# A change to a kernel

A Trainium2 kernel in raw Bass. Each change is traced through the code before it is run; then its result is given, and at the end why.

## The inputs

From the reference program:

~~~python
kernel_name = 'mk_decoder_postln_d4_seqx_r4_11e1e7'
~~~

The reference program's inputs, by name, type and shape:

~~~text
x: float32 [2, 1024, 256]
ctx_1024: float32 [2, 77, 256]
mask_S2_ik0: int32 [77]
mask_BxS2_bf0: bool [2, 77]
mask_Bx1xSxS2_ik1: int32 [2, 1, 1024, 77]
L0_attn_w_i: float32 [256]
L0_attn_w_f: float32 [256]
L0_attn_w_h: float32 [256]
L0_xattn_qkv_w: float32 [768, 256]
L0_xattn_proj_w: float32 [256, 256]
L0_xattn_proj_b: float32 [256]
L0_ffn_W_exp: float32 [256, 1024]
L0_ffn_b_exp: float32 [1024]
L0_ffn_up_weights: float32 [10, 512, 2, 2]
L0_ffn_up_bias: float32 [1024]
L0_ffn_down_weights: float32 [10, 512, 2, 2]
L0_ffn_W_con: float32 [1024, 256]
L0_ffn_b_con: float32 [256]
L0_ffn_down_bias: float32 [256]
L1_attn_Wq: float32 [256, 256]
L1_attn_bq: float32 [256]
L1_attn_Wk: float32 [256, 256]
L1_attn_bk: float32 [256]
L1_attn_Wv: float32 [256, 256]
L1_attn_bv: float32 [256]
L1_attn_Wo: float32 [256, 256]
L1_attn_bo: float32 [256]
L1_xattn_Wq: float32 [256, 256]
L1_xattn_Wk: float32 [256, 256]
L1_xattn_Wv: float32 [256, 256]
L1_xattn_Wo: float32 [256, 256]
L1_ffn_Wr: float32 [256, 8]
L1_ffn_Wg: float32 [8, 256, 512]
L1_ffn_Wu: float32 [8, 256, 512]
L1_ffn_Wd: float32 [8, 512, 256]
L1_ffn_Sg: float32 [256, 512]
L1_ffn_Su: float32 [256, 512]
L1_ffn_Sd: float32 [512, 256]
L2_attn_Wq: float32 [16, 16]
L2_attn_Wk: float32 [16, 16]
L2_attn_Wv: float32 [16, 16]
L2_attn_W_out: float32 [256, 256]
L2_attn_b_out: float32 [256]
L2_xattn_Wq: float32 [256, 64]
L2_xattn_bq: float32 [64]
L2_xattn_Wk: float32 [256, 64]
L2_xattn_bk: float32 [64]
L2_ffn_gate_W: float32 [256, 8]
L2_ffn_W1: float32 [8, 256, 128]
L2_ffn_b1: float32 [8, 128]
L2_ffn_W2: float32 [8, 128, 256]
L2_ffn_b2: float32 [8, 256]
L2_ffn_Ws1: float32 [256, 128]
L2_ffn_bs1: float32 [128]
L2_ffn_Ws2: float32 [128, 256]
L2_ffn_bs2: float32 [256]
L2_ffn_route_scale: float32 []
L3_attn_Wq: float32 [256, 256]
L3_attn_Wk: float32 [256, 256]
L3_attn_Wv: float32 [256, 256]
L3_attn_Wo: float32 [256, 256]
L3_xattn_Wq: float32 [256, 256]
L3_xattn_Wk: float32 [256, 256]
L3_xattn_Wv: float32 [256, 256]
L3_xattn_Wo: float32 [256, 256]
L3_ffn_router_w: float32 [256, 16]
L3_ffn_router_b: float32 [16]
L3_ffn_w1: float32 [16, 256, 512]
L3_ffn_b1: float32 [16, 512]
L3_ffn_w2: float32 [16, 512, 256]
L3_ffn_b2: float32 [16, 256]
~~~

## The kernel

This version passes the check below. Parts that the changes do not touch are left out, as marked.

~~~python
from contextlib import ExitStack
import concourse.bass as bass
from concourse import mybir
F32 = mybir.dt.float32
F32R = mybir.dt.float32r
BF16 = mybir.dt.bfloat16
I32 = mybir.dt.int32
U8 = mybir.dt.uint8
U32 = mybir.dt.uint32
ALU = mybir.AluOpType
ACT = mybir.ActivationFunctionType
AX = mybir.AxisListType
P = 128
D = 256
KT = D // P
NB = 2
S = 1024
T = NB * S
NT = T // P
CH = 512
NCH = T // CH
M = 77
H = 16
HD = D // H
HU = 4
NU = H // HU
# ... lines 27 to 39 left out
def sems(nc, names):
    return named(**{n: nc.alloc_semaphore(f"{n}_{tag()}") for n in names.split()})
def sbuf(nc, st, name, shape, dt=F32):
    return st.enter_context(nc.sbuf_tensor(f"{name}_{tag()}", shape, dt))
def psum(nc, st, name, shape, dt=F32):
    return st.enter_context(nc.psum_tensor(f"{name}_{tag()}", shape, dt))
def over(ap, n):
    return ap.unsqueeze(1).broadcast_to([ap.shape[0], n, ap.shape[1]])
# ... lines 48 to 104 left out
def row_norm(nc, env, products, rows=None, kept=True, ahead=None, masks=None):
    RING = 6
    TRING = 2
    LAG = 5
# ... lines 109 to 218 left out
NS = 10
# ... lines 220 to 232 left out
def down_stages(nc, dram, down, first, n):
# ... lines 234 to 242 left out
    def run(pool):
        if first == 0:
            pool.wait_ge(s.down_loaded, 16)
        done = 0
        for i in range(n):
            pool.wait_ge(coef_ready[i % 2], 16 * (i // 2 + 1))
            done = butterfly_stage(pool, down.w[:, :, :], down.tmp[:, :, :], down.coef[:, i % 2], 2 ** (NS - 1 - first - i),
                                   s.d_step, done)
    return load, run
def min_gru(nc, env, dram, beside):
    with ExitStack() as st:
# ... lines 254 to 265 left out
        with nc.Block() as block:
            items = [(k, b) for k in range(KT) for b in range(NB)]
# ... lines 268 to 347 left out
def wide_cross(nc, env, dram, beside):
    scale = float(32 ** -0.5)
    NK = NB * M
    HT = NT // NB
    with ExitStack() as st:
# ... lines 353 to 358 left out
        keep = sbuf(nc, st, "keep", [M, 1])
# ... lines 360 to 369 left out
        with ExitStack() as inner:
# ... lines 371 to 390 left out
            def _(pe):
# ... lines 392 to 409 left out
                for b in range(NB):
                    if b:
                        pe.wait_ge(s.sub_done, b)
                    for t in range(HT):
                        tok = (b * HT + t) * P
# ... lines 415 to 477 left out
        def proj(pe, t, out, kept):
            b, half, j = t // J // 2, t // J % 2, t % J
            for k in range(KT):
                mm = pe.matmul(out, o[:, b * HT + KT * j + k, half * P:(half + 1) * P], projT[:, k, :], start=(k == 0), stop=False,
                               skip_group_check=True)
            return mm
        row_norm(nc, env, proj, rows=rows, kept=False)
def butterfly_ffn(nc, env, dram, down, ahead):
    F = FF
    NF = F // P
    with ExitStack() as st:
# ... lines 489 to 496 left out
        with ExitStack() as inner:
# ... lines 498 to 503 left out
            s = sems(nc, "up_loaded row_loaded coef_u0 coef_u1 coef_u2 u_step b_step con_ready con_kept bias_ready bias_kept side_bias x_hi_done "
# ... lines 505 to 522 left out
            def _(act):
                act.activation(x_hi[:, :, :], env.xT[:, :, :], ACT.Copy).then_inc(s.x_hi_done, 1)
# ... lines 525 to 529 left out
            def _(dve):
# ... lines 531 to 536 left out
                dve.tensor_tensor(x_lo[:, :, :], env.xT[:, :, :], x_hi[:, :, :].bitcast(F32), ALU.subtract).then_inc(s.split, 1)
                dve.wait_ge(s.up_hi_done, 1)
                dve.tensor_tensor(up_lo[:, :, :], up_w[:, :, :], up_hi[:, :, :].bitcast(F32), ALU.subtract).then_inc(s.split, 1)
                dve.wait_ge(s.con_hi_done, 1)
                dve.tensor_tensor(con_lo[:, :, :], con_ps[:, :, :], con_hi[:, :, :].bitcast(F32), ALU.subtract).then_inc(s.split, 1)
                dve.wait_ge(s.side_bias, 48)
                dve.wait_ge(s.bias_ready, 1)
                dve.tensor_tensor(up_b[:, :], bias_ps[:, :], bias2[:, 0:NF], ALU.add).then_inc(s.bias_kept, 1)
                dve.tensor_tensor(y_bias[:, :], bias2[:, NF:NF + KT], bias2[:, NF + KT:], ALU.add).then_inc(s.bias_kept, 1)
# ... lines 546 to 553 left out
            def _(pe):
# ... lines 555 to 561 left out
                mm.then_inc(s.bias_ready, 1)
        TC = CH // P
        y = env.x[:, :, :].rearrange("p t (k n) -> p t k n", k=KT)
        with ExitStack() as inner:
# ... lines 566 to 568 left out
            s = sems(nc, "hid_ready gelu_done hi_done lo_done y_ready y_kept")
# ... lines 570 to 606 left out
            def _(dve):
                for n in range(NCH + 1):
                    for f in range(NF if n < NCH else 0):
# ... lines 610 to 615 left out
                        dve.tensor_tensor(hid_lo[:, n % 2, f, :], lift[:, i % 4, :], hid_hi[:, n % 2, f, :].bitcast(F32),
                                          ALU.subtract).then_inc(s.lo_done, 1)
                    if n:
                        dve.wait_ge(s.y_ready, n)
                        for k in range(KT):
                            add = dve.tensor_scalar(y[:, (n - 1) * TC:n * TC, k, :], y_ps[:, (n - 1) % 2, k].rearrange("p (t n) -> p t n", n=P),
                                                    y_bias[:, k:k + 1], None, ALU.add)
                        add.then_inc(s.y_kept, 1)
        row_norm(nc, env, turned(env, lambda k, t: y[:, t, k, :]), kept=False, ahead=ahead)
def steps_of(kind, half):
    lo, hi = half * CH, (half + 1) * CH
# ... lines 627 to 630 left out
    if kind == "window":
        tiles = [(j, max(lo, j * P), min(hi, j * P + WINQ)) for j in range(S // P)]
        return [t for t in tiles if t[1] < t[2]]
    return [(0, lo, hi)]
def self_steps(kind):
    if kind == "window":
        packs = (((0, 0, 192), (1, 128, 320)), ((2, 256, 448), (3, 384, 512)),
                 ((3, 512, 576), (4, 512, 704), (5, 640, 832)), ((6, 768, 960), (7, 896, 1024)))
    else:
        packs = [(step,) for half in range(S // CH) for step in steps_of(kind, half)]
    return [[(j, lo, hi, sum(h - l for _, l, h in pack[:i])) for i, (j, lo, hi) in enumerate(pack)] for pack in packs]
def self_chunks(kind):
    if kind == "window":
        return [[(t, max(0, t * P - WIN), (t + 1) * P, t % 2 * WINQ) for t in (n, n + 1)] for n in range(0, S // P, 2)]
    out = []
    for half in range(S // CH):
        tiles = range(half * CH // P, (half + 1) * CH // P)
        ends = {t: S if kind == "full" else (t + 1) * P for t in tiles}
# ... lines 649 to 651 left out
def stacked_attention(nc, env, dram, kind, scale, w_count, ahead=None):
    TL = S // P
    HALVES = S // CH
    TH = TL // HALVES
    RING = 3
    SLOTS = 3
    PROBS = 3
    LAG = 2
    steps, chunks = self_steps(kind), self_chunks(kind)
    nS, nC = len(steps), len(chunks)
    units = [(b, u) for b in range(NB) for u in range(NU)]
    N = len(units)
    NS, NC = N * nS, N * nC
    LEAD = 10
# ... lines 666 to 671 stand in the diff
    opens = [i == 0 or half_of[i] != half_of[i - 1] for i in range(nS)]
# ... lines 673 to 688 stand in the diff
        return [i // nC * HALVES + chunk_half[i % nC] for i in spots
                if i % nC == nC - 1 or chunk_half[i % nC] != chunk_half[i % nC + 1]]
    entries, holders, taken = {}, [], [0, 0]
    def enter(key, by_dve):
# ... lines 693 to 699 stand in the diff
            enter(("piece", c, a), 1)
        for n in turns_due(c):
            enter(("turn", n), 1)
        for item in projections_due(c):
            enter(item, int(item[0] == "values" and biased))
    def masked_sides(step):
        j, lo, hi, _ = steps[step % nS][0]
        return [(1, 0, 0, P)] if kind == "causal" and lo == j * P else []
    cleaned_by = [0]
    for step in range(NS):
        cleaned_by.append(cleaned_by[-1] + len(masked_sides(step)))
    with ExitStack() as st:
        wo = sbuf(nc, st, "wo", [P, KT, D])
        bo = sbuf(nc, st, "bo", [P, D]) if "bo" in dram else None
        o = sbuf(nc, st, "o", [P, KT, T])
        with ExitStack() as inner:
# ... lines 716 to 722 stand in the diff
            prob = sbuf(nc, inner, "prob", [P, PROBS, HU, CH])
            cmax = sbuf(nc, inner, "cmax", [P, HU, TL, NP])
            negc = sbuf(nc, inner, "negc", [P, 2, HU, TH])
            crow = sbuf(nc, inner, "crow", [HU * TH, 2, P], F32R)
# ... lines 727 to 733 stand in the diff
            acc = psum(nc, inner, "acc", [P, CH])
            block = inner.enter_context(nc.Block())
            c_loaded = (s.c_loaded0, s.c_loaded1)
# ... lines 737 to 743 stand in the diff
                return ring[:, entries[key][0] % RING, :]
            def filled(key):
                return entries[key][1] + 1
            def freed(e):
                by_dve, count = holders[e]
# ... lines 749 to 784 stand in the diff
                for g in range(N):
                    if g + 1 < N:
                        stack(g + 1)
                    for half in range(HALVES):
                        n = g * HALVES + half
                        sp.wait_ge(*freed_of(("turn", n)))
                        for p in range(2):
                            sp.dma_start(qst[HP:P:64, g % SLOTS, p, half * CH:(half + 1) * CH].bitcast(F32),
                                         crow[2 * TH * p:2 * TH * (p + 1), n % 2, :].bitcast(F32)).then_inc(c_loaded[half], 16)
                sp.wait_ge(s.wo_loaded, 16 * (1 + (bo is not None)))
            @block.gpsimd
            def _(pool):
                def divide(step):
                    g, half = step // nS, half_of[step % nS]
                    hc, u = g * HALVES + half, units[g][1]
                    blocks = byq[:, :].rearrange("p (n r) -> p n r", r=2 * HD)
                    to = pair[:, half, :].rearrange("p (n r) -> p n r", r=2 * HD)[:, :, u % 2 * HD:(u % 2 + 1) * HD]
                    pool.wait_ge(s.inverted, hc + 1)
                    if g >= 2:
# ... lines 804 to 815 stand in the diff
                            split(item)
# ... lines 817 to 829 stand in the diff
                pool.memset(v[:, :, :, :, HD:HD + 1], 1.0).then_inc(s.ones_ready, 1)
                pool.memset(v[:, :, :, :, HD + 1:], 0.0).then_inc(s.ones_ready, 1)
                for c in range(LEAD):
                    splits_due(c)
                if bo is not None:
                    pool.wait_ge(s.wo_loaded, 32)
                for step in range(NS + LAG + 1):
                    if closing(step - LAG - 1):
                        divide(step - LAG - 1)
                    if step >= NS:
                        continue
                    for i, (sign, base, c0, c1) in enumerate(masked_sides(step)):
                        if i:
                            pool.wait_ge(s.cleaned, cleaned_by[step] + i)
                        else:
                            pool.wait_ge(s.exp_done, 2 * (step + 1))
                        to = prob[:, step % PROBS, :, c0:c1]
                        pool.affine_select(out=to, in_=to, compare_op=ALU.is_ge, fill=0.0, base=base,
                                           pattern=[[0, HU], [sign, c1 - c0]], channel_multiplier=-sign).then_inc(s.cleaned, 1)
                    if bo is not None and step % nS in (nS // 3, nS // 2):
                        t = 2 * (step // nS) + (step % nS == nS // 2)
                        pool.tensor_tensor(env.x[:, t, :], env.x[:, t, :], bo[:, :], ALU.add)
                    if step + LEAD < NC:
                        splits_due(step + LEAD)
            @block.tensor
            def _(pe):
                def room(key):
# ... lines 857 to 870 stand in the diff
                    key = ("values", k, x)
# ... lines 872 to 879 stand in the diff
                    mm.then_inc(s.dve_filled if biased else s.act_filled, 1)
                def group(step, p, c):
                    pack = steps[step % nS] if step is not None else []
                    chunk = chunks[c % nC] if c is not None else []
                    if pack:
                        g = step // nS
                        if step:
                            pe.wait_ge(s.exp_done, 2 * (step - 1) + p + 1)
                        if p == 0 and opens[step % nS]:
                            pe.wait_ge(c_loaded[half_of[step % nS]], 32 * (g + 1))
                    if chunk:
                        gm = c // nC
# ... lines 892 to 898 stand in the diff
                        j, lo, hi, _ = pack[0]
                        rows = slice(64 * side, 64 * (side + 1))
                        mm = pe.matmul(st_ps[:, p, side, 0:hi - lo], kst[rows, g % SLOTS, p, j * P:(j + 1) * P], qst[rows, g % SLOTS, p, lo:hi],
                                       start=True, stop=True, skip_group_check=True)
                        if side:
                            mm.then_inc(s.s_ready, 1)
                    for side in range(2 if chunk else 0):
                        key = ("piece", c, 2 * (1 - p) + side)
                        room(key)
                        rows = slice(64 * side, 64 * side + HP)
                        mm = pe.matmul(spot(key)[:, 0:k1 - k0], qst[rows, gm % SLOTS, 1 - p, t * P:(t + 1) * P],
                                       kst[rows, gm % SLOTS, 1 - p, k0:k1], start=True, stop=(not masked), skip_group_check=True)
                        if not masked:
                            mm.then_inc(s.dve_filled, 1)
                    for side in range(2 if chunk and masked else 0):
                        to = spot(("piece", c, 2 * (1 - p) + side))
                        pe.matmul(to[:, k1 - k0 - P:k1 - k0], env.identb[:, :], env.causal_qk[:, :], start=False, stop=True,
                                  skip_group_check=True).then_inc(s.dve_filled, 1)
                def extras(c):
                    for n in turns_due(c):
                        key = ("turn", n)
                        room(key)
                        pe.wait_ge(s.neg_ready, n + 1)
                        pe.transpose(spot(key)[0:HU * TH, 0:P], negc[:, n % 2].rearrange("p a t -> p (a t)"), env.ident[:, :])\
                          .then_inc(s.dve_filled, 1)
                    for what, g, x in projections_due(c):
                        if what == "values":
# ... lines 926 to 952 stand in the diff
                        group(None, p, c)
                    extras(c)
                pe.wait_ge(s.ones_ready, 2)
                for step in range(NS):
# ... lines 957 to 991 stand in the diff
                        if what != "values":
                            keep(what, g, x)
# ... lines 994 to 1001 stand in the diff
                    n = steps[step % nS][-1]
                    n = n[3] + n[2] - n[1]
                    for p in range(2):
                        if step >= PROBS:
                            act.wait_ge(s.av_done, step - PROBS + 1)
                        act.wait_ge(s.s_ready, 2 * step + p + 1)
                        act.activation(prob[:, step % PROBS, 2 * p:2 * p + 2, 0:n], st_ps[:, p, :, 0:n], ACT.Exp, scale=scale)\
                           .then_inc(s.exp_done, 1)
# ... lines 1010 to 1012 left out
            def _(dve):
                def pieces(c, heads):
                    g, i = divmod(c, nC)
                    for a in heads:
                        key = ("piece", c, a)
                        dve.wait_ge(s.dve_filled, filled(key))
                        if g:
                            dve.wait_ge(s.neg_ready, (g - 1) * HALVES + chunk_half[i] + 1)
                        t, k0, k1, _ = chunks[i][0]
                        dve.tensor_reduce(cmax[:, a, t:t + 1, k0 // CH], spot(key)[:, 0:k1 - k0], AX.X, ALU.max)\
                           .then_inc(s.dve_freed, 1)
                def keep_values(k, x):
                    key = ("values", k, x)
                    m = units[2 * k][1] // 2
# ... lines 1027 to 1034 stand in the diff
                    half = n % HALVES
                    dve.wait_ge(*freed_of(("piece", c, 1)))
                    dve.tensor_reduce(negc[:, n % 2], cmax[:, :, half * TH:(half + 1) * TH, :], AX.X, ALU.max, negate=True)\
                       .then_inc(s.neg_ready, 1)
                def extras(c):
                    if c % nC == nC - 1 or chunk_half[c % nC] != chunk_half[c % nC + 1]:
                        negate(c)
                    for n in turns_due(c):
                        key = ("turn", n)
                        dve.wait_ge(s.dve_filled, filled(key))
                        if n >= 2:
                            dve.wait_ge(c_loaded[n % 2], 32 * (n // 2))
                        dve.tensor_copy(crow[:, n % 2, :], spot(key)[0:HU * TH, 0:P]).then_inc(s.dve_freed, 1)
                    for what, b, x in projections_due(c):
                        if what == "values" and biased:
                            keep_values(b, x)
                def turned(step):
                    hc = step // nS * HALVES + half_of[step % nS]
                    dve.wait_ge(s.av_done, step + 1)
                    if hc:
                        dve.wait_ge(s.divided, hc)
                    dve.transpose(byq[:, :], acc[:, :]).then_inc(s.turned, 1)
                    dve.wait_ge(s.turned, hc + 1)
                    dve.reciprocal(inv[:, :], byq[:, :].rearrange("p (n r) -> p n r", r=2 * HD)[:, :, HD]).then_inc(s.inverted, 1)
                def put(step):
                    g, half = step // nS, half_of[step % nS]
                    b, u = units[g]
# ... lines 1062 to 1064 left out
                for slot in range(SLOTS):
                    dve.memset(kst[:, slot, :, :].bitcast(F32), 1.0).then_inc(s.k_cleared, 1)
                dve.wait_ge(s.max_cleared, 1)
                if biased:
                    dve.wait_ge(s.bv_loaded, 16)
# ... lines 1070 to 1084 left out
        def project(pe, t, out, kept):
            for g in range(KT):
                mm = pe.matmul(out, o[:, g, t * P:(t + 1) * P], wo[:, g, :], start=(g == 0), stop=(g == KT - 1), skip_group_check=True)
            return mm
        row_norm(nc, env, project, ahead=ahead)
def self_attention(nc, env, dram, kind, scale, weights, w_count, ahead=None, masks=None):
    TL = S // P
    HALVES = S // CH
    TH = TL // HALVES
    RING = 3
    SLOTS = 3
    PROBS = 3
    LAG = 2
    steps, chunks = self_steps(kind), self_chunks(kind)
    nS, nC = len(steps), len(chunks)
    units = [(b, u) for b in range(NB) for u in range(NU)]
    N = len(units)
    NS, NC = N * nS, N * nC
    LEAD = nC
# ... lines 1104 to 1106 left out
    opens = [i == 0 or half_of[i] != half_of[i - 1] for i in range(nS)]
    closes = [i == nS - 1 or half_of[i] != half_of[i + 1] for i in range(nS)]
    chunk_half = [chunk[0][0] // TH for chunk in chunks]
    NP = max(k0 // CH for chunk in chunks for _, k0, _, _ in chunk) + 1 if kind != "window" else 1
    QUART = S // 4
    project_at = (0, 0, 1, 1, 1, 2, 2, 2) if kind == "window" else (0, 1, *range(nC - 8, nC - 2))
    def part(k0):
        return k0 // CH if kind != "window" else 0
    def projections_due(c):
        g, i = divmod(c, nC)
        items = []
# ... lines 1118 to 1132 left out
    for half in range(HALVES):
        for what in ("keys", "queries"):
# ... lines 1135 to 1141 left out
        for item in projections_due(c):
            enter(item, int(item[0] == "values" and biased))
    def masked_sides(step):
        sides = []
        for j, lo, hi, at in steps[step % nS] if kind != "full" else ():
            off, n = lo - j * P, hi - lo
            if off < P:
                sides.append((1, off, at, at + min(n, P - off)))
            if kind == "window" and off + n > WIN:
                skip = max(0, WIN - off)
                sides.append((-1, WIN - 1 - off - skip, at + skip, at + n))
        return sides
    cleaned_by = [0]
    for step in range(NS):
        cleaned_by.append(cleaned_by[-1] + len(masked_sides(step)))
    with ExitStack() as st:
# ... lines 1158 to 1160 left out
        with ExitStack() as inner:
            bv = sbuf(nc, inner, "bv", [P, D]) if biased else None
# ... lines 1163 to 1165 left out
            prob = sbuf(nc, inner, "prob", [P, PROBS, HU, CH])
# ... lines 1167 to 1172 left out
            s = sems(nc, "wo_loaded bv_loaded ones_ready act_filled act_freed dve_filled dve_freed neg_ready c_loaded0 c_loaded1 s_ready exp_done "
# ... lines 1174 to 1176 left out
            acc = psum(nc, inner, "acc", [P, CH])
# ... lines 1178 to 1181 left out
            def spot(key):
                return ring[:, entries[key][0] % RING, :]
# ... lines 1184 to 1188 left out
            def freed_of(key):
                return freed(entries[key][0])
            @block.sync
            def _(sp):
                if biased:
                    sp.dma_start(bv[:, :], dram["bv"].partition_broadcast(P)).then_inc(s.bv_loaded, 16)
# ... lines 1195 to 1203 left out
            def _(pool):
                def divide(step):
# ... lines 1206 to 1208 left out
                    to = pair[:, half, :].rearrange("p (n r) -> p n r", r=2 * HD)[:, :, u % 2 * HD:(u % 2 + 1) * HD]
# ... lines 1210 to 1218 left out
                for step in range(NS + LAG + 1):
# ... lines 1220 to 1223 left out
                    for i, (sign, base, c0, c1) in enumerate(masked_sides(step)):
# ... lines 1225 to 1228 left out
                        to = prob[:, step % PROBS, :, c0:c1]
# ... lines 1230 to 1235 left out
            def _(pe):
# ... lines 1237 to 1240 left out
                def project(what, g, x):
                    key = (what, g, x)
                    b, u = units[g]
                    tok = b * S + x * QUART
                    room(key)
                    w = wk if what == "keys" else wq
                    for k in range(KT):
                        mm = pe.matmul(spot(key)[:, 0:QUART], w[:, k, u * P:(u + 1) * P], env.xT[:, k, tok:tok + QUART], start=(k == 0), stop=(k == KT - 1), skip_group_check=True)
                    mm.then_inc(s.act_filled, 1)
                def project_values(b, x):
                    key = ("values", b, x)
                    room(key)
                    tok = b * S + x * P
                    for k in range(KT):
                        mm = pe.matmul(spot(key)[:, 0:D], env.xT[:, k, tok:tok + P], wv[:, k, :], start=(k == 0), stop=(k == KT - 1),
                                       skip_group_check=True)
                    mm.then_inc(s.dve_filled if biased else s.act_filled, 1)
                def group(step, p, c):
# ... lines 1259 to 1271 left out
                    for i in range(max(len(pack), len(chunk))):
                        if i < len(pack):
                            j, lo, hi, at = pack[i]
# ... lines 1275 to 1281 left out
                        if i < len(chunk):
                            t, k0, k1, at = chunk[i]
# ... lines 1284 to 1293 left out
                    for side in range(2 if chunk and masked else 0):
                        to = spot(("piece", c, 2 * (1 - p) + side))
                        if kind == "causal":
                            n = chunk[0][2] - chunk[0][1]
                            mm = pe.matmul(to[:, n - P:n], env.identb[:, :], env.causal_qk[:, :], start=False, stop=True,
                                           skip_group_check=True)
# ... lines 1300 to 1302 left out
                        else:
                            pe.matmul(to[:, 0:P], env.identb[:, :], env.window_qk[:, WIN:], start=False, stop=True, skip_group_check=True)
                            mm = pe.matmul(to[:, WINQ:2 * WINQ], env.identb[:, :], env.window_qk[:, :], start=False, stop=True,
                                           skip_group_check=True)
# ... lines 1307 to 1319 left out
                def weigh(step):
                    g, i = divmod(step, nS)
                    b, u = units[g]
                    half = half_of[i]
                    hc = g * HALVES + half
                    if masked_sides(step):
                        pe.wait_ge(s.cleaned, cleaned_by[step + 1])
                    else:
                        pe.wait_ge(s.exp_done, 2 * (step + 1))
                    if opens[i]:
                        pe.wait_ge(*freed_of(("values", b, 7 if kind == "full" or half else 3)))
                        if hc:
                            pe.wait_ge(s.turned, hc)
                    for n, (j, lo, hi, at) in enumerate(steps[i]):
                        for a in range(HU):
                            mm = pe.matmul(acc[32 * a:32 * (a + 1), lo - half * CH:hi - half * CH],
                                           v[:, b, j, u * HU + a, :], prob[:, step % PROBS, a, at:at + hi - lo],
                                           start=(opens[i] and n == 0), stop=closes[i], skip_group_check=True)
                    mm.then_inc(s.av_done, 1)
# ... lines 1339 to 1359 left out
            def _(act):
                def keep(what, g, x):
                    key = (what, g, x)
                    u = units[g][1]
                    to, bias = (kT, bk) if what == "keys" else (qT, bq)
                    act.wait_ge(s.act_filled, filled(key))
                    act.activation(to[:, g % SLOTS, x * QUART:(x + 1) * QUART], spot(key)[:, 0:QUART], ACT.Identity, bias=bias[:, u:u + 1])\
                       .then_inc(s.act_freed, 1)
# ... lines 1368 to 1469 left out
        def project(pe, t, out, kept):
            for g in range(KT):
                mm = pe.matmul(out, o[:, g, t * P:(t + 1) * P], wo[:, g, :], start=(g == 0), stop=(g == KT - 1), skip_group_check=True)
            return mm
        row_norm(nc, env, project, ahead=ahead, masks=masks)
def cross_attention(nc, env, dram, kind, hd, scale, weights, w_count, mask=None, ahead=None):
    G = HD // hd
    NX = H // G // HU
# ... lines 1478 to 1480 left out
    LEAD = 2
    SLOTS = LEAD + 2
    HALVES = S // CH
    units = [(b, u) for b in range(NB) for u in range(NX)]
    N = len(units)
    W = NX * P
# ... lines 1487 to 1489 left out
    at = 2 * KT * W
# ... lines 1491 to 1604 left out
                def weigh(g, h, gg):
                    b, u = units[g]
                    n = (g * HALVES + h) * G + gg
                    pe.wait_ge(s.exp_done, 2 * (g * HALVES + h + 1))
                    if n:
                        pe.wait_ge(s.turned, n)
                    for a in range(HU):
                        mm = pe.matmul(acc[32 * a:32 * a + VW, :], v[:, b, (u * HU + a) * G + gg, :],
                                       prob[:, (g * HALVES + h) % 2, a, :], start=True, stop=True, skip_group_check=True)
                    mm.then_inc(s.av_done, 1)
# ... lines 1615 to 1648 left out
                def keep(g, h):
                    u = units[g][1]
                    i = g * HALVES + h
                    act.wait_ge(s.q_ready, i + 1)
                    act.activation(qT[:, g % SLOTS, h * CH:(h + 1) * CH], pr_ps[:, :], ACT.Identity, bias=bq[:, u:u + 1])\
                       .then_inc(s.q_kept, 1)
# ... lines 1655 to 1740 left out
            def project(pe, t, out, kept):
                for g in range(KT):
                    mm = pe.matmul(out, o[:, g, t * P:(t + 1) * P], wo[:, g, :], start=(g == 0), stop=(g == KT - 1), skip_group_check=True)
                return mm
# ... lines 1745 to 1747 left out
def moe(nc, env, dram, E, F, topk, glu, score, shared, per=1, ahead=None):
    NF = per * F // P
    NG = (E + shared) // per
    CT = 1024
# ... lines 1752 to 1754 left out
    NW = 2 if glu else 1
    NWE = NW * KT * per * F + NF * D
# ... lines 1757 to 2010 left out
def routed_moe(nc, env, dram, E, K, F, glu, shared, out=None, ahead=None):
    NF = F // P
    NW = 2 if glu else 1
# ... lines 2014 to 2017 left out
    NWE = NW * KT * F + NF * D
    biased = not glu
    ROW = NWE + (NF if biased else 0)
    WB = 4 if glu else 6
# ... lines 2022 to 2288 left out
            def keep(t0):
                for t in range(t0, t0 + GT):
                    act_e.wait_ge(s.spun, t + 1)
                    act_e.activation(env.xT[:, :, t * P:(t + 1) * P], B[:, t % 2, 0:D].rearrange("p (k n) -> p k n", k=KT), ACT.Copy)\
                         .then_inc(s.kept, 1)
# ... lines 2294 to 2457 left out
        env = named(
            w_ready=nc.alloc_semaphore("w_ready"), w3=sbuf(nc, st, "w3", [P, 3, KT, D]), pad_dram=d["pad_mask"],
            pad_qk=sbuf(nc, st, "pad_qk", [P, NB, M], BF16), pad_kq=sbuf(nc, st, "pad_kq", [M, NB, 1]), sel16=sbuf(nc, st, "sel16", [P, HU]), sel8=sbuf(nc, st, "sel8", [P, HU]),
            rows_dram=d["rows_dram"], ys_dram=d["ys_dram"],
            xT=sbuf(nc, st, "xT", [P, KT, T]), x=sbuf(nc, st, "x", [P, NT, D]), ctxT=sbuf(nc, st, "ctxT", [P, KT, NB * M]),
            ident=sbuf(nc, st, "ident", [P, P]), identb=sbuf(nc, st, "identb", [P, P], BF16),
# ... lines 2464 to 2599 left out
        parts = [lanes(quads(wq, hd)), lanes(quads(wk, hd))] + ([] if wv is None else [lanes(wv)])
# ... lines 2601 to 2651 left out
~~~

## The check

Each version is built for the chip and then run in the instruction-level simulator with its race detector on. The run must end, and the outputs must be finite and agree with the reference within bounds. A version can fail by a data race, a semaphore race, a deadlock, NaN or inf, wrong values, a read of memory that it has not written, or a refusal by the build. The simulator fills memory that was never written with NaN and refuses most reads of bytes that still belong to an earlier tile.

## Change 1, to the kernel above

~~~diff
--- before.py
+++ after.py
@@ -666,6 +666,7 @@
     HP = 3 * HD
     COPIES = 3 * HU
     GROUPS = N // 2
+    FIRST = 12
     wq, wk, wv = env.w3[:, 0], env.w3[:, 1], env.w3[:, 2]
     biased = "bv" in dram
     half_of = [pack[0][1] // CH for pack in steps]
@@ -673,16 +674,21 @@
     closes = [i == nS - 1 or half_of[i] != half_of[i + 1] for i in range(nS)]
     chunk_half = [chunk[0][0] // TH for chunk in chunks]
     NP = max(k0 // CH for chunk in chunks for _, k0, _, _ in chunk) + 1
-    splits = [(what, k, half) for k in range(GROUPS) for what in ("keys", "queries") for half in range(HALVES)]
+    QUART = S // 4
+    splits = [(what, k, x) for k in range(GROUPS) for what in ("keys", "queries") for x in range(4)]
+    late = 2 if kind == "causal" else 0
+    split_at = [nC // 2 + x + (x > 1 and kind == "full") for x in range(8 - late)]
+    values_at = (3, 5, 6, 7) if kind == "causal" else (2, 3, 4, 5)
     def projections_due(c):
         g, i = divmod(c, nC)
+        k = g // 2 + 1
         items = []
-        for x in range(4):
-            if g % 2 == 0 and g // 2 + 1 < GROUPS and i == nC // 2 + x * (nC // 2) // 4:
-                items.append(splits[4 * (g // 2 + 1) + x])
-        for x in range(2):
-            if i == nC // 3 + x and (g == 0 or g % 2 and g // 2 + 1 < GROUPS):
-                items.append(("values", (g + 1) // 2, x))
+        if k < GROUPS and g % 2 == 0 and i in split_at:
+            items.append(splits[8 * k + split_at.index(i)])
+        if k < GROUPS and g % 2 and 1 <= i <= late:
+            items.append(splits[8 * k + 7 - late + i])
+        if i in values_at and (g == 0 or g % 2 and k < GROUPS):
+            items.append(("values", (g + 1) // 2, values_at.index(i)))
         return items
     def turns_due(c):
         spots = [c - 1] * (c > 0) + [c] * (c == NC - 1)
@@ -693,7 +699,7 @@
         entries[key] = (len(holders), taken[by_dve])
         taken[by_dve] += 1
         holders.append((by_dve, taken[by_dve]))
-    for item in splits[0:4]:
+    for item in splits[0:8]:
         enter(item, 0)
     for c in range(NC):
         for a in (2, 3, 0, 1):
@@ -716,7 +722,7 @@
             bv = sbuf(nc, inner, "bv", [P, D]) if biased else None
             bias = sbuf(nc, inner, "bias", [P, 2, KT])
             parts = sbuf(nc, inner, "parts", [P, 2, 2, S], F32R)
-            raw = sbuf(nc, inner, "raw", [P, 2, CH])
+            raw = sbuf(nc, inner, "raw", [P, 4, QUART])
             qst = sbuf(nc, inner, "qst", [P, SLOTS, 2, S], F32R)
             kst = sbuf(nc, inner, "kst", [P, SLOTS, 2, S], F32R)
             v = sbuf(nc, inner, "v", [P, 2, TL, H // 2, 2 * HD])
@@ -727,7 +733,7 @@
             byq = sbuf(nc, inner, "byq", [P, CH])
             pair = sbuf(nc, inner, "pair", [P, HALVES, CH])
             inv = sbuf(nc, inner, "inv", [P, CH // (2 * HD)])
-            s = sems(nc, "bias_ready q_cleared k_cleared hi_kept split stacked0 stacked1 stacked2 opened wo_loaded bv_loaded ones_ready act_filled act_freed dve_filled dve_freed neg_ready c_loaded0 c_loaded1 s_ready exp_done "
+            s = sems(nc, "bias_ready q_cleared k_cleared hi_kept split stacked0 stacked1 stacked2 opened opened_low wo_loaded bv_loaded ones_ready act_filled act_freed dve_filled dve_freed neg_ready c_loaded0 c_loaded1 s_ready exp_done "
                          "cleaned av_done turned inverted divided evacuated max_cleared")
             st_ps = psum(nc, inner, "st_ps", [P, 2, 2, CH])
             ring = psum(nc, inner, "ring", [P, RING, CH])
@@ -737,7 +743,7 @@
             stacked = (s.stacked0, s.stacked1, s.stacked2)
             loaded_biases = 16 * sum(n in dram for n in ("bq", "bk"))
             def stacks_done(g):
-                return stacked[g % SLOTS], 16 * COPIES * (2 * (g // SLOTS + 1) - (g % SLOTS == 0))
+                return stacked[g % SLOTS], 16 * (2 * COPIES * (g // SLOTS + 1) - FIRST * (g % SLOTS == 0))
             def closing(step):
                 return 0 <= step < NS and closes[step % nS]
             def spot(key):
@@ -749,36 +755,38 @@
                 return (s.dve_freed if by_dve else s.act_freed), count
             def freed_of(key):
                 return freed(entries[key][0])
-            def copy_keys(eng, g, done):
-                u = units[g][1]
-                for h in range(HU):
-                    at, row = 64 * (h % 2), (u % 2 * HU + h) * HD
-                    for r, part in enumerate((0, 1, 0)):
-                        eng.dma_start(kst[at + r * HD:at + (r + 1) * HD, g % SLOTS, h // 2, :].bitcast(F32),
-                                      parts[row:row + HD, 0, part, :].bitcast(F32)).then_inc(done, 16)
+            def copy(eng, g, h, keys, parts_of_rows, done):
+                at, row = 64 * (h % 2), (units[g][1] % 2 * HU + h) * HD
+                to = kst if keys else qst
+                for r, part in parts_of_rows:
+                    eng.dma_start(to[at + r * HD:at + (r + 1) * HD, g % SLOTS, h // 2, :].bitcast(F32),
+                                  parts[row:row + HD, 1 - keys, part, :].bitcast(F32)).then_inc(done, 16)
+            KEY_ROWS = ((0, 0), (2, 0), (1, 1))
+            QUERY_ROWS = ((0, 0), (1, 0), (2, 1))
             @block.sync
             def _(sp):
                 def stack(g):
-                    u = units[g][1]
                     if g >= SLOTS:
                         sp.wait_ge(s.s_ready, 2 * nS * (g - SLOTS + 1))
                     else:
                         sp.wait_ge(s.q_cleared, g + 1)
                         sp.wait_ge(s.k_cleared, g + 1)
-                    sp.wait_ge(s.split, 4 * (g // 2 + 1))
+                    sp.wait_ge(s.split, 8 * (g // 2 + 1))
                     for h in range(HU):
-                        at, row = 64 * (h % 2), (u % 2 * HU + h) * HD
-                        for r, part in enumerate((0, 0, 1)):
-                            sp.dma_start(qst[at + r * HD:at + (r + 1) * HD, g % SLOTS, h // 2, :].bitcast(F32),
-                                         parts[row:row + HD, 1, part, :].bitcast(F32)).then_inc(stacked[g % SLOTS], 16)
-                    if g:
-                        copy_keys(sp, g, stacked[g % SLOTS])
+                        copy(sp, g, h, 1, KEY_ROWS, stacked[g % SLOTS])
+                        copy(sp, g, h, 0, QUERY_ROWS, stacked[g % SLOTS])
                 for i, n in enumerate(("bq", "bk")):
                     if n in dram:
                         sp.dma_start(bias[:, i, :], dram[n]).then_inc(s.bias_ready, 16)
                 if biased:
                     sp.dma_start(bv[:, :], dram["bv"].partition_broadcast(P)).then_inc(s.bv_loaded, 16)
-                stack(0)
+                sp.wait_ge(s.k_cleared, 1)
+                sp.wait_ge(s.hi_kept, 4)
+                for h in range(HU):
+                    copy(sp, 0, h, 1, KEY_ROWS[0:2], stacked[0])
+                sp.wait_ge(s.split, 4)
+                for h in range(HU):
+                    copy(sp, 0, h, 1, KEY_ROWS[2:], stacked[0])
                 if bo is not None:
                     sp.dma_start(bo[:, :], dram["bo"].partition_broadcast(P)).then_inc(s.wo_loaded, 16)
                 sp.dma_start(wo[:, :, :], dram["Wo"].rearrange("(g p) n -> p g n", p=P)).then_inc(s.wo_loaded, 16)
@@ -804,12 +812,12 @@
                         pool.wait_ge(s.evacuated, HALVES * (g // 2 - 1) + half + 1)
                     pool.tensor_tensor(to, blocks[:, :, 0:HD], last(inv[:, :], HD), ALU.mult).then_inc(s.divided, 1)
                 def split(item):
-                    what, k, half = item
+                    what, k, x = item
                     n = splits.index(item)
                     which = int(what == "queries")
-                    hi, lo = (parts[:, which, part, half * CH:(half + 1) * CH] for part in range(2))
+                    hi, lo = (parts[:, which, part, x * QUART:(x + 1) * QUART] for part in range(2))
                     pool.wait_ge(*freed_of(item))
-                    pool.tensor_tensor(lo, raw[:, n % 2, :], hi.bitcast(F32), ALU.subtract).then_inc(s.split, 1)
+                    pool.tensor_tensor(lo, raw[:, n % 4, :], hi.bitcast(F32), ALU.subtract).then_inc(s.split, 1)
                 def splits_due(c):
                     for item in projections_due(c):
                         if item[0] != "values":
@@ -817,13 +825,12 @@
                 if not loaded_biases:
                     pool.memset(bias[:, :, :], 0.0).then_inc(s.bias_ready, 16)
                 pool.memset(qst[:, 0, :, :].bitcast(F32), 0.0).then_inc(s.q_cleared, 1)
-                for item in splits[0:2]:
+                for item in splits[0:8]:
                     split(item)
-                pool.wait_ge(s.split, 2)
-                pool.wait_ge(s.k_cleared, 1)
-                copy_keys(pool, 0, s.opened)
-                for item in splits[2:4]:
-                    split(item)
+                pool.wait_ge(s.q_cleared, 1)
+                pool.wait_ge(s.split, 8)
+                for h in range(HU):
+                    copy(pool, 0, h, 0, QUERY_ROWS[2:], s.opened_low)
                 pool.memset(cmax[:, :, :, :], -3e38).then_inc(s.max_cleared, 1)
                 for slot in range(1, SLOTS):
                     pool.memset(qst[:, slot, :, :].bitcast(F32), 0.0).then_inc(s.q_cleared, 1)
@@ -857,14 +864,14 @@
                     e = entries[key][0]
                     if e >= RING:
                         pe.wait_ge(*freed(e - RING))
-                def project(what, k, half):
-                    key = (what, k, half)
+                def project(what, k, x):
+                    key = (what, k, x)
                     b, u = units[2 * k]
-                    m, tok = u // 2, b * S + half * CH
+                    m, tok = u // 2, b * S + x * QUART
                     room(key)
                     w = wk if what == "keys" else wq
                     for kt in range(KT):
-                        mm = pe.matmul(spot(key), w[:, kt, m * P:(m + 1) * P], env.xT[:, kt, tok:tok + CH], start=(kt == 0),
+                        mm = pe.matmul(spot(key)[:, 0:QUART], w[:, kt, m * P:(m + 1) * P], env.xT[:, kt, tok:tok + QUART], start=(kt == 0),
                                        stop=(kt == KT - 1), skip_group_check=True)
                     mm.then_inc(s.act_filled, 1)
                 def project_values(k, x):
@@ -872,8 +879,8 @@
                     b, u = units[2 * k]
                     m = u // 2
                     room(key)
-                    for i in range(HU):
-                        tok = b * S + (x * HU + i) * P
+                    for i in range(2):
+                        tok = b * S + (x * 2 + i) * P
                         for kt in range(KT):
                             mm = pe.matmul(spot(key)[:, i * P:(i + 1) * P], env.xT[:, kt, tok:tok + P], wv[:, kt, m * P:(m + 1) * P],
                                            start=(i == 0 and kt == 0), stop=(kt == KT - 1), skip_group_check=True)
@@ -892,7 +899,8 @@
                         if p == 0 and c % nC == 0:
                             pe.wait_ge(*stacks_done(gm))
                             if gm == 0:
-                                pe.wait_ge(s.opened, 16 * COPIES)
+                                pe.wait_ge(s.opened, 16 * 2 * HU)
+                                pe.wait_ge(s.opened_low, 16 * HU)
                         t, k0, k1, _ = chunk[0]
                         masked = kind == "causal" and k1 == (t + 1) * P
                     for side in range(2 if pack else 0):
@@ -926,27 +934,31 @@
                             project_values(g, x)
                         else:
                             project(what, g, x)
-                def weigh(step):
+                def weigh(step, later):
                     g, i = divmod(step, nS)
-                    b, u = units[g]
                     half = half_of[i]
                     hc = g * HALVES + half
-                    if masked_sides(step):
-                        pe.wait_ge(s.cleaned, cleaned_by[step + 1])
-                    else:
-                        pe.wait_ge(s.exp_done, 2 * (step + 1))
-                    if opens[i]:
-                        pe.wait_ge(*freed_of(("values", g // 2, 1 if kind == "full" or half else 0)))
+                    j, lo, hi, _ = steps[i][0]
+                    n = hi - lo
+                    mid = n // 2 if n == CH else n
+                    c0, c1 = (mid, n) if later else (0, mid)
+                    if not later:
+                        if masked_sides(step):
+                            pe.wait_ge(s.cleaned, cleaned_by[step + 1])
+                        else:
+                            pe.wait_ge(s.exp_done, 2 * (step + 1))
+                    if opens[i] and not later:
+                        pe.wait_ge(*freed_of(("values", g // 2, 3 if kind == "full" or half else 1)))
                         if hc:
                             pe.wait_ge(s.turned, hc)
-                    for n, (j, lo, hi, at) in enumerate(steps[i]):
-                        for a in range(HU):
-                            mm = pe.matmul(acc[32 * a:32 * (a + 1), lo - half * CH:hi - half * CH],
-                                           v[:, g // 2 % 2, j, u % 2 * HU + a, :], prob[:, step % PROBS, a, at:at + hi - lo],
-                                           start=(opens[i] and n == 0), stop=closes[i], skip_group_check=True)
-                    mm.then_inc(s.av_done, 1)
+                    for a in range(HU if c1 > c0 else 0):
+                        mm = pe.matmul(acc[32 * a:32 * (a + 1), lo - half * CH + c0:lo - half * CH + c1],
+                                       v[:, g // 2 % 2, j, units[g][1] % 2 * HU + a, :], prob[:, step % PROBS, a, c0:c1],
+                                       start=(opens[i] and not later), stop=closes[i], skip_group_check=True)
+                        if a == HU - 1 and c1 == n:
+                            mm.then_inc(s.av_done, 1)
                 pe.wait_ge(env.w_ready, w_count)
-                for item in splits[0:4]:
+                for item in splits[0:8]:
                     project(*item)
                 for c in range(LEAD):
                     for p in range(2):
@@ -957,35 +969,40 @@
                     c = step + LEAD if step + LEAD < NC else None
                     group(step, 0, c)
                     if step >= LAG:
-                        weigh(step - LAG)
+                        weigh(step - LAG, False)
                     group(step, 1, c)
+                    if step >= LAG:
+                        weigh(step - LAG, True)
                     if c is not None:
                         extras(c)
                 for step in range(NS - LAG, NS):
-                    weigh(step)
+                    weigh(step, False)
+                    weigh(step, True)
             @block.scalar
             def _(act):
-                def keep(what, k, half):
-                    key = (what, k, half)
+                def keep(what, k, x):
+                    key = (what, k, x)
                     n = splits.index(key)
                     which, m = int(what == "queries"), units[2 * k][1] // 2
                     act.wait_ge(s.act_filled, filled(key))
-                    if k and half == 0:
+                    if k and x == 0:
                         for g in (2 * k - 2, 2 * k - 1):
                             act.wait_ge(*stacks_done(g))
                         if k == 1:
-                            act.wait_ge(s.opened, 16 * COPIES)
-                    if n >= 2:
-                        act.wait_ge(s.split, n - 1)
+                            act.wait_ge(s.opened, 16 * 2 * HU)
+                            act.wait_ge(s.opened_low, 16 * HU)
+                    if n >= 4:
+                        act.wait_ge(s.split, n - 3)
                     bias_of = bias[:, 1 - which, m:m + 1]
-                    act.activation(parts[:, which, 0, half * CH:(half + 1) * CH], spot(key), ACT.Identity, bias=bias_of)
-                    act.activation(raw[:, n % 2, :], spot(key), ACT.Identity, bias=bias_of).then_inc(s.act_freed, 1)
+                    act.activation(parts[:, which, 0, x * QUART:(x + 1) * QUART], spot(key)[:, 0:QUART], ACT.Identity, bias=bias_of)\
+                       .then_inc(s.hi_kept, 1)
+                    act.activation(raw[:, n % 4, :], spot(key)[:, 0:QUART], ACT.Identity, bias=bias_of).then_inc(s.act_freed, 1)
                 def keep_values(k, x):
                     key = ("values", k, x)
                     act.wait_ge(s.act_filled, filled(key))
                     if k >= 2:
                         act.wait_ge(s.av_done, 2 * nS * (k - 1))
-                    act.activation(v[:, k % 2, x * HU:(x + 1) * HU, :, 0:HD], spot(key).rearrange("p (i h d) -> p i h d", i=HU, h=H // 2),
+                    act.activation(v[:, k % 2, 2 * x:2 * x + 2, :, 0:HD], spot(key)[:, 0:D].rearrange("p (i h d) -> p i h d", i=2, h=H // 2),
                                    ACT.Copy).then_inc(s.act_freed, 1)
                 def extras(c):
                     for what, g, x in projections_due(c):
@@ -994,8 +1011,12 @@
                         elif not biased:
                             keep_values(g, x)
                 act.wait_ge(s.bias_ready, loaded_biases or 16)
-                for item in splits[0:4]:
+                for item in splits[0:8]:
                     keep(*item)
+                act.wait_ge(s.q_cleared, 1)
+                act.wait_ge(s.hi_kept, 8)
+                for h in range(HU):
+                    copy(act, 0, h, 0, QUERY_ROWS[0:2], s.opened)
                 for c in range(LEAD):
                     extras(c)
                 for step in range(NS):
@@ -1027,8 +1048,8 @@
                     dve.wait_ge(s.dve_filled, filled(key))
                     if k >= 2:
                         dve.wait_ge(s.av_done, 2 * nS * (k - 1))
-                    dve.tensor_tensor(v[:, k % 2, x * HU:(x + 1) * HU, :, 0:HD], spot(key).rearrange("p (i h d) -> p i h d", i=HU, h=H // 2),
-                                      over(bv[:, m * P:(m + 1) * P], HU).rearrange("p i (h d) -> p i h d", h=H // 2), ALU.add)\
+                    dve.tensor_tensor(v[:, k % 2, 2 * x:2 * x + 2, :, 0:HD], spot(key)[:, 0:D].rearrange("p (i h d) -> p i h d", i=2, h=H // 2),
+                                      over(bv[:, m * P:(m + 1) * P], 2).rearrange("p i (h d) -> p i h d", h=H // 2), ALU.add)\
                        .then_inc(s.dve_freed, 1)
                 def negate(c):
                     n = c // nC * HALVES + chunk_half[c % nC]
~~~

### Trace

1. Hunks in order.
 - Constants: `FIRST = 12` and `QUART` are added. `splits` becomes 8 quarter items per group, with new `split_at`, `late` and `values_at` schedules; `enter` takes `splits[0:8]`.
 - `raw` becomes [P,4,QUART], and the semaphore `opened_low` is added.
 - `stacks_done` changes, and one `copy` helper replaces `copy_keys`. Unit 0's copies are divided among sp, act and pool.
 - `split`, `project` and `keep` work on 256 columns. Values work on two tiles per entry, with x from 0 to 3.
 - `weigh` is cut in two, around `group(step, 1, c)`.

2. DMA counts. HU=4 and COPIES=12. Unit 0 on sp issues 4·2 key-high copies and 4·1 key-low copies, so stacked0 reaches 12·16=192. `stacks_done(0)` = 16·(24−12) = 192. For g=3 it asks 16·(48−12) = 576, which is 192 plus 24·16. For g=1 it asks 384. Act gives `opened` 8·16=128, as asked by `16 * 2 * HU`; pool gives `opened_low` 64. The counts agree. Could stack(3) raise stacked0 before act has waited for 192? It first waits for split 16, which needs group 1's keeps, and those follow act's wait. Closed.

3. Rows of the copies. Old keys used parts (0,1,0) and queries (0,0,1). `KEY_ROWS` gives rows 0 and 2 high, row 1 low; `QUERY_ROWS` gives rows 0 and 1 high, row 2 low. These are the same maps, and `1 - keys` selects keys at 0 and queries at 1. Sp's high key copies wait hi_kept 4, which is four key quarters. Act waits hi_kept 8 and q_cleared 1 before its query copies. Sp's low copies wait split 4 and pool's wait split 8. The Trainium skill (DMA page) says only the full increment shows that data landed; every reader here waits for the full total.

4. Raw ring. Item n writes `raw[:, n % 4]` after split ≥ n−3. For n=4 that is 1, so item 0 has been read. For n=8 it is 5, so item 4 has been read. Pool reads after `freed_of(item)`, which is incremented by the raw activation following the high one on act. This closes provided items are produced in index order with none missing.

5. Group 0 at startup. PE projects eight items through RING=3, act frees them, and pool splits them. Act's keep of n=7 waits split 4, and pool has no wait on the later DMAs before that. No cycle appears. Sp needs k_cleared 1, which the vector engine supplies at its start.

6. Weigh. For n=512, `mid` is 256. The first call writes columns 0..255 with start on an opening step; the second writes 256..511 without start. Does the second add to stale sums? The Trainium skill (PSUM page) says a `first_mm` clears written bits over the whole bank in the quadrants written, and a clear bit means overwrite. Each head a writes its own quadrant 32a, so columns 256..511 are overwritten. `av_done` rises only when `c1 == n`: in the second call for 512, in the first for narrower widths. That is once per step. Act's exp for step s needs weigh(s−3), which PE finishes in step s−1, so PROBS=3 still moves.

7. Values. Each entry holds 2·128=256 columns, viewed as i=2, h=8, d=16, and goes to tiles 2x and 2x+1. The first causal half waits for x=1 (tiles 0..3), the later half or the full kind for x=3 (tiles 0..7). This matches.

8. Schedule, causal. Half 0 has four tiles of one piece, half 1 four tiles of two, so nC=12. `split_at` = 6..11 holds items 0..5. Items 6 and 7 fall at odd g with i=1 and 2: 8k+7−2+1 = 8k+6, then 8k+7. All eight are made in order. For k=1 they end at c=14, and stack(2) is needed at c=24; the next turn that sp serves (n=2) comes at c=16, after c=14. Values at 3, 5, 6, 7 come after the late splits. The causal schedule closes.

9. Schedule, full. Here `ends` is S for every tile. A piece holds at most CH=512 keys, since one ring bank holds 512 fp32 and `cmax` is indexed by `k0 // CH`, so each of eight tiles has two pieces and nC=16. With `late` = 0, `split_at` = [8+x+(x>1)] = 8, 9, 11, 12, 13, 14, 15, 16. But `i` comes from `divmod(c, nC)` and never exceeds 15. Does any other branch make the eighth item? `1 <= i <= late` is empty for late 0. So ("queries", k, 3) is never entered, projected or split for k ≥ 1.

10. Following that. Group 0 gives 8 splits through `splits[0:8]`, and group 1 gives 7, total 15. Sp's stack(2) runs `sp.wait_ge(s.split, 8 * (g // 2 + 1))` = 16. Group 2's items come due at g=2, i=8, that is c=40; but PE at c=32 waits `stacks_done(2)`, whose copies sp has not issued. PE waits for sp, sp for pool's split, and pool for items behind PE. Nothing else increments `split`, so the cycle is permanent. No key lookup fails at build, because only due items are looked up.

11. Which kind is called? The call of `stacked_attention` is in lines left out. The diff writes separate schedules for "full" (`x > 1 and kind == "full"`, values at 2..5), which suggests that a layer of that kind runs; a causal-only program would avoid step 10.

12. Other new operands. DMAs move F32 views without a cast, from act, sp and pool. `raw` keeps its 4 KiB per partition. The operand shapes of the narrowed activations and matmuls agree.

13. Weighing. All accesses close for the causal schedule. The full schedule loses its last query quarter and stalls on every schedule at stack(2). The forecast is a hang, with the unseen call as the main doubt; if only causal runs, the riskiest access is the second weigh half, closed by the opening start in the same quadrant.

Verdict before the run: it deadlocks (chance of passing: 42 in 100).

### Result

The version deadlocked.

~~~text
DeadlockException: Deadlock detected!
simulate(): machine quiescent with 53 timeline(s) still parked — deadlock:
  core 0 I-12687: parked on SemWait { wait: SyncWait { sync_type: semaphore, id: 109, ant_name: Some("split_451"), wait_mode: sem_ge_imm, wait_value: Some(16), wait_reg: None }, receive_overhead_ns: 0 }
  core 0 I-12935: parked on SemWait { wait: SyncWait { sync_type: semaphore, id: 130, ant_name: Some("inverted_472"), wait_mode: sem_ge_imm, wait_value: Some(2), wait_reg: None }, receive_overhead_ns: 35 }
[cut]
~~~

## Trying a fix

Steps 9 and 10 found this fault: with `late` = 0, group 1's eighth item gets slot 16 and `split` ends at 15, short of the printed 16. The parked `inverted` wait for 2 is likely pool's divide of unit 0, half 1. Setting `late` to 1 supplies the item.

~~~diff
--- before.py
+++ after.py
@@ -677,5 +677,5 @@
     QUART = S // 4
     splits = [(what, k, x) for k in range(GROUPS) for what in ("keys", "queries") for x in range(4)]
-    late = 2 if kind == "causal" else 0
+    late = 2 if kind == "causal" else 1
     split_at = [nC // 2 + x + (x > 1 and kind == "full") for x in range(8 - late)]
     values_at = (3, 5, 6, 7) if kind == "causal" else (2, 3, 4, 5)
~~~

For the full kind `split_at` becomes 8, 9, 11 to 15, and item 8k+7 falls at i=1 of the odd unit, before the values at 2 to 5. Group 1 ends at c=17, while PE's first wait on sp's turn 2 comes at step 16, c=26, so `split` reaches 16 in time. Item order and the raw ring hold, and the causal schedule is unchanged. A hidden race in the new startup copies or a fault in the halved weighing remains the main risk. Chance of passing: 87 in 100.

The patched version passed the check.

The pass confirms that the added item ends the hang. The patch cures the fault and gives up no part of the change; the last query quarter of each later group moves to c=17, 49 and 81 in the full kind. The forecast's c=17 and "step 16, c=26" take nC and nS as 16, which left-out lines set. No other place needs mending. The patched version was not run on a chip.

## Why change 1 failed

A wait above all the increments that can come before it never passes; this follows from the code. Before the change the four items fell at `nC // 2 + x * (nC // 2) // 4` with x up to 3, always below nC, so each was due. A chip would hang too (not run); the Trainium skill's page on hangs names unsatisfiable semaphore waits as a cause.

The trace in hindsight. The forecast was right. Step 9 decided it, together with the first half of step 10, which counts the increments against the wait.

Step 10 is false in "PE at c=32 waits `stacks_done(2)`". With nS and nC of 16, PE stops earlier, in step 16 with c=26, on `c_loaded` 64, because `stack(2)` stands before unit 1's turn copies on the sync queue. The parked wait for inverted 2 fits that place: at c=32, PE would be in step 22, after `weigh(15)`.

Step 9's nC rests on left-out lines, and step 11's doubt whether "full" is called rested on a left-out call. The patched version alters only the kinds other than "causal", and it passed, which settles that doubt.

To carry over. When a change respaces a schedule matched against a modulo index, list its entries for every kind and check that the last is below the modulus. Then compare the increments it yields with the wait that counts them.
